# A change to a kernel

A Trainium2 kernel in raw Bass. Each change is traced through the code before it is run; then its result is given, and at the end why.

## The inputs

The reference program's inputs, by name, type and shape:

~~~text
x: float32 [2, 512, 128]
cond_256: float32 [2, 32]
L0_cond_rms_w: float32 [128]
L0_cond_wg_W: float32 [128, 8]
L0_cond_wg_b: float32 [8]
L0_cond_gg_W: float32 [32, 8]
L0_cond_gg_b: float32 [8]
L0_cond_W1: float32 [8, 128, 256]
L0_cond_b1: float32 [8, 256]
L0_cond_W2: float32 [8, 256, 256]
L0_cond_b2: float32 [8, 256]
L0_cond_W3: float32 [8, 256, 128]
L0_cond_b3: float32 [8, 128]
L0_ffn_q_w: float32 [128, 128]
L0_ffn_q_b: float32 [128]
L0_ffn_k_w: float32 [128, 64]
L0_ffn_k_b: float32 [64]
L0_ffn_v_w: float32 [128, 64]
L0_ffn_v_b: float32 [64]
L0_ffn_o_w: float32 [128, 128]
L0_ffn_o_b: float32 [128]
L0_ffn_router_w: float32 [128, 8]
L0_ffn_router_b: float32 [8]
L0_ffn_w1: float32 [8, 128, 256]
L0_ffn_b1: float32 [8, 256]
L0_ffn_w2: float32 [8, 256, 128]
L0_ffn_b2: float32 [8, 128]
L1_cond_Wqkv: float32 [384, 128]
L1_cond_bqkv: float32 [384]
L1_cond_Wout: float32 [128, 128]
L1_cond_bout: float32 [128]
L1_cond_Wc1: float32 [128, 160]
L1_cond_bc1: float32 [128]
L1_cond_Wc2: float32 [16, 128]
L1_cond_bc2: float32 [16]
L1_cond_We1: float32 [128, 32]
L1_cond_be1: float32 [128]
L1_cond_We2: float32 [128, 128]
L1_cond_be2: float32 [128]
L1_cond_ln_g: float32 [128]
L1_cond_ln_b: float32 [128]
L1_ffn_router_w: float32 [16, 128]
L1_ffn_router_b: float32 [16]
L1_ffn_w1: float32 [16, 128, 512]
L1_ffn_b1: float32 [16, 512]
L1_ffn_w2: float32 [16, 512, 128]
L1_ffn_b2: float32 [16, 128]
~~~

## The kernel

This version passes the check below. Parts that the changes do not touch are left out, as marked.

~~~python
import concourse.bass as bass
from concourse import mybir
from contextlib import ExitStack
P = 128
B, S, D = 2, 512, 128
TPB = S // P
NT = B * TPB
EA, MA = 8, 256
EB, MB = 8, 256
EC, MC = 16, 512
CAP = 160
NSLOT = EC * CAP
NST = NSLOT // P
H = 16
HPG = 4
NG = H // HPG
SL = 32
VW = 16
HD = (4, 8)
FC = MC // P
CD = 32
FI = 0.3 * 0.7
# ... lines 23 to 31 left out
def places(fields):
    at, out = 0, {}
# ... lines 34 to 39 left out
def build(nc, x_tok_d, xT_d, early_d, late_d, sel_d, wa_d, wb_d, wc_d, out_d):
    F32, F32R, BF16, U32 = mybir.dt.float32, mybir.dt.float32r, mybir.dt.bfloat16, mybir.dt.uint32
    ALU, ACT, AX = mybir.AluOpType, mybir.ActivationFunctionType, mybir.AxisListType
    ctx = ExitStack()
    with ctx:
        def sb(name, shape, dt=F32):
            return ctx.enter_context(nc.sbuf_tensor(name, shape, dt))
# ... lines 47 to 52 left out
        xT, yT = xT_yT[:, 0, :], xT_yT[:, 1, :]
        mlaT = xT
        early = sb("early", [P, EARLY_N])
        late = sb("late", [P, LATE_N])
        sel = sb("sel", [P, NG, 4, P], F32R)
        wa = sb("wa", [P, EA, 4 * MA])
        wb = sb("wb", [P, EB, 2 * MB])
        wc_late = sb("wc_late", [P, EC // 2, 2 * MC])
        wc = [wa[:, e, :] if e < EC // 2 else wc_late[:, e - EC // 2, :] for e in range(EC)]
# ... lines 62 to 74 left out
        cw = sb("cw", [P, NT, EA])
        c0 = sb("c0", [P, NT, D])
        y = c0
        work = sb("work", [P, 4608])
        moe = work[:, 0:NT * D].rearrange("p (t d) -> p t d", d=D)
        h1 = work[:, 1024:2048].rearrange("p (c s) -> p c s", c=2)
# ... lines 81 to 98 stand in the diff
        rT = sb("rT", [P, B])
        bc1c = sb("bc1c", [P, B])
        fz = sb("fz", [B, D])
        fst = sb("fst", [B, 6])
        fag = sb("fag", [B, 2])
        fsd = sb("fsd", [B, 4])
        fpT = sb("fpT", [P, B])
        fe = sb("fe", [B, S])
        faT = sb("faT", [P, TPB, B])
        coh = sb("coh", [P, TPB, H])
        coh2 = sb("coh2", [P, B, TPB, H])
        vsum = sb("vsum", [P, B, P])
        ohb = sb("ohb", [P, NT, EC], BF16)
        before_b = sb("before_b", [P, P], BF16)
        ones_b = sb("ones_b", [P, P], BF16)
        pos = sb("pos", [P, 2, NT])
        slot = sb("slot", [P, 2, NT])
        kept = sb("kept", [P, 2, NT])
        gate = sb("gate", [P, 2, NT])
# ... lines 118 to 126 stand in the diff
        got = xT_yT[:, :, :].rearrange("p k (t d) -> p k t d", d=D)
        PS = ctx.enter_context(nc.psum_tensor("PS", [P, 8, 512], F32))
        SLOTS = {"m0": (0, 1), "m1": (1, 2), "s0": (2, 4), "s1": (4, 6), "pv": (6, 7), "mi": (7, 8)}
        full = {s: sem("full_" + s) for s in SLOTS}
        taken = {s: sem("taken_" + s) for s in SLOTS}
        def ps(s):
            a, b = SLOTS[s]
            return PS[:, a, :] if b == a + 1 else PS[:, a:b, :]
        x_in, xT_in, early_in, late_in, sel_in = (sem(n) for n in ("x_in", "xT_in", "early_in", "late_in", "sel_in"))
        wa_in = [sem(f"wa_in{e}") for e in range(EA)]
        wb_in = sem("wb_in")
        wc_in = [sem(f"wc_in{q}") for q in range(4)]
# ... lines 139 to 146 left out
        H_done, L_done = sem("high_parts"), sem("low_parts")
        V_ready = sem("V_ready")
        stack_ready = sem("stack_ready")
        MP_ready, Qm_ready = sem("maxima_placed"), sem("Qm_ready")
        pv_read = sem("exps_used")
# ... lines 152 to 154 left out
        coh_z, coh_e = sem("coh_shifted"), sem("coh_expd")
# ... lines 156 to 167 left out
        def la(name):
            a, b = LATE_AT[name]
            return late[:, a:b]
        ident = ea("ident")
        filled_at = {}
        def wait_full(eng, key):
            s, n = filled_at[key]
            eng.wait_ge(full[s], n)
            return ps(s)
        def wait_taken(eng, key):
# ... lines 178 to 183 stand in the diff
            fills = {s: 0 for s in SLOTS}
            mm = nc.tensor.matmul
            def claim(key, s):
                if fills[s]:
                    pe.wait_ge(taken[s], fills[s])
                fills[s] += 1
                filled_at[key] = (s, fills[s])
                return ps(s)
            def filled(last, key):
                last.then_inc(full[filled_at[key][0]], 1)
            def transposes(key, s, tiles, n=P, k=P):
                p = claim(key, s)
                for i, t in enumerate(tiles):
                    last = nc.tensor.transpose(p[0:n, i * P:i * P + k] if k == P else p[0:n, i * k:(i + 1) * k],
                                               t, ident[0:k, 0:k])
                filled(last, key)
            def field(step):
                if step == 0:
                    pe.wait_ge(late_in, 16)
                    p = claim("field0", "mi")
                    mm(p[:, 0:B], la("we1"), ea("cond"), start=True, stop=True)
                    filled(mm(p[:, B:2 * B], la("wc1c"), ea("cond"), start=True, stop=True), "field0")
                elif step == 1:
                    pe.wait_ge(field_rT, 1)
                    p = claim("field1", "mi")
                    filled(mm(p[0:B, 0:P], rT[:, :], la("we2"), start=True, stop=True), "field1")
                elif step == 2:
# ... lines 211 to 252 left out
            def a_out(n):
# ... lines 254 to 261 left out
                filled(last, ("a3", n))
            def row_weights_bias(kind, rows):
                pe.wait_ge(cw_ready, 1 if kind == "a" else 2)
                p = claim((kind, "cwT"), "pv")
                for t in range(TPB):
                    last = nc.tensor.transpose(p[0:EA, t * P:(t + 1) * P], cw[:, t, :], ident)
                filled(last, (kind, "cwT"))
                p = claim((kind, "cwT2"), "mi")
                for t in range(TPB):
                    last = nc.tensor.transpose(p[0:EA, t * P:(t + 1) * P], cw[:, TPB + t, :], ident)
                filled(last, (kind, "cwT2"))
                for b, (key, s) in enumerate((("cwT", "pv"), ("cwT2", "mi"))):
                    wait_taken(pe, (kind, key))
                    p = claim((kind, "bias", b), s)
                    for t in range(TPB):
                        o = (b * TPB + t) * P
                        last = mm(p[:, t * P:(t + 1) * P], cwT[:, o:o + P], rows[0:EA, :], start=True, stop=True)
                    filled(last, (kind, "bias", b))
# ... lines 280 to 283 left out
                a_h1(n)
                a_out(n - 1)
                a_h2(n)
                if 3 <= n < 8:
                    field(n - 3)
            a_out(NAB - 1)
# ... lines 290 to 367 stand in the diff
                        last.then_inc(pv_read, 1)
                    else:
                        filled(last, (L, "pv", G))
# ... lines 371 to 418 stand in the diff
            p = claim("bl", "m0")
            for t in range(NT):
                last = mm(p[:, t * EB:(t + 1) * EB], mlaT[:, t * P:(t + 1) * P], la("rb_w"), start=True, stop=True)
            filled(last, "bl")
            pe.wait_ge(wb_in, 16)
            def b_h1(n):
                b, e = divmod(n, EB)
                p = claim(("b1", n), f"s{n % 2}")
                for c in range(2):
                    last = mm(p[:, c, :], wb[:, e, c * P:(c + 1) * P], mlaT[:, b * S:(b + 1) * S], start=True, stop=True)
                filled(last, ("b1", n))
            def b_out(n):
# ... lines 431 to 433 left out
                p = claim(("b2", n), "m1" if n % 2 else "m0")
                for t in range(TPB):
                    for k in range(2):
                        o = MB + k * P
                        last = mm(p[:, t * P:(t + 1) * P], hb[:, k, t * P:(t + 1) * P], wb[:, e, o:o + P],
                                  start=(k == 0), stop=(k == 1))
                filled(last, ("b2", n))
            b_h1(0)
            b_h1(1)
            row_weights_bias("b", la("b2b"))
# ... lines 444 to 448 left out
            wait_taken(pe, ("yT", B - 1))
# ... lines 450 to 467 left out
            def c_h1(e):
                if e % 4 == 0:
                    pe.wait_ge(wc_in[e // 4], 16)
# ... lines 471 to 492 left out
        def _(act):
            A = nc.scalar.activation
            def field(step):
                if step == 0:
                    p = wait_full(act, "field0")
                    A(rT[:, :], p[:, 0:B], ACT.Relu, bias=la("be1")).then_inc(field_rT, 1)
                    A(bc1c[:, :], p[:, B:2 * B], ACT.Identity, bias=la("bc1")).then_inc(taken["mi"], 1)
                elif step == 1:
                    act.wait_ge(field_var, 1)
                    A(fsd[:, 1:2], fsd[:, 0:1], ACT.Sqrt).then_inc(field_sd, 1)
                elif step == 3:
                    act.wait_ge(field_mx, 1)
                    p = wait_full(act, "field3")
                    A(fe[:, :], p[0:B, :], ACT.Exp, bias=fsd[:, 2:3], accum_out=fsd[:, 3:4]).then_inc(field_exp, 1)
            act.wait_ge(x_in, 16)
            for t in range(NT):
                last = A(moe[:, t, :], x_tok[:, t, :], ACT.Square, accum_out=ssq[:, t:t + 1])
            last.then_inc(ssq_done, 1)
            act.wait_ge(var_done, 1)
            A(rstd[:, :], ssq[:, :], ACT.Sqrt).then_inc(sd_done, 1)
            act.wait_ge(shifted, 1)
            A(pr[:, :, 0:EA], lg[:, :, 0:EA], ACT.Exp).then_inc(expd, 1)
            for n in range(NAB):
                p = wait_full(act, ("a1", n))
                e = n % EA
                for c in range(2):
                    o = EARLY_AT["b1a"][0] + 2 * e + c
                    last = A(h1[:, c, :], p[:, c, :], ACT.Relu, bias=early[:, o:o + 1])
                last.then_inc(taken["s0"], 1)
# ... lines 522 to 579 stand in the diff
            for n in range(NAB):
                p = wait_full(act, ("b1", n))
                e = n % EB
                if n >= 2:
                    wait_full(act, ("b2", n - 2))
                hb = h1 if n % 2 == 0 else h2
                for c in range(2):
                    o = LATE_AT["b1b"][0] + 2 * e + c
                    last = A(hb[:, c, :], p[:, c, :], ACT.Gelu, bias=late[:, o:o + 1])
# ... lines 589 to 591 left out
            A(gate[:, 1, :], gden[:, :], ACT.Exp).then_inc(gexp, 1)
            for q in range(1, NST // 4, 2):
                p = wait_full(act, ("pk", q))
                A(pkT[:, q * 512:(q + 1) * 512], p, ACT.Copy).then_inc(taken[filled_at[("pk", q)][0]], 1)
            for e in range(EC):
# ... lines 597 to 599 left out
                for c in range(FC):
                    o = LATE_AT["b1c"][0] + FC * e + c
                    last = A(hC[:, e % 2, c, :], p[:, c // 2, (c % 2) * CAP:(c % 2 + 1) * CAP], ACT.Gelu,
                             bias=late[:, o:o + 1])
                last.then_inc(taken[f"s{e % 2}"], 1)
            for q in range(1, NST // 4, 2):
                p = wait_full(act, ("eo", q))
                A(eo_tok[:, 4 * q:4 * q + 4, :].rearrange("p t d -> p (t d)"), p, ACT.Copy).then_inc(
                    taken[filled_at[("eo", q)][0]], 1)
        @block.vector
        def _(dve):
            V = nc.vector
            links = [0]
            def link(ins):
                links[0] += 1
                ins.then_inc(dve_chain, 1)
                dve.wait_ge(dve_chain, links[0])
# ... lines 617 to 630 left out
            def softmax8(nth):
                link(V.reduce_max(rmx[:, :], lg[:, :, 0:8], AX.X))
                V.tensor_tensor(lg[:, :, 0:8], lg[:, :, 0:8], wide(rmx[:, :], 8), ALU.subtract).then_inc(shifted, 1)
# ... lines 634 to 637 left out
            V.memset(Kp[:, :, :, :].rearrange("p a j s -> p (a j s)").bitcast(F32), 0.0).then_inc(clear0, 1)
# ... lines 639 to 644 left out
            V.tensor_scalar(wgs[:, :], ea("wg"), ea("rms"), None, ALU.mult).then_inc(gate_w_ready, 1)
            dve.wait_ge(ssq_done, 1)
            V.tensor_scalar(ssq[:, :], ssq[:, :], 1.0 / D, 1e-6, ALU.mult, ALU.add).then_inc(var_done, 1)
            p = wait_full(dve, "gb")
            pv = p[:, 0:B * EA].rearrange("p (b e) -> p b e", b=B)
            V.tensor_tensor(gbias[:, :, :], pv, ea("gg_b").unsqueeze(1).to_broadcast([P, B, EA]), ALU.add).then_inc(taken["mi"], 1)
# ... lines 651 to 655 left out
            pv = p[:, 0:NT * EA].rearrange("p (t e) -> p t e", e=EA)
            V.tensor_tensor(lg[:, :, 0:EA], pv, wide(rstd[:, :], EA), ALU.mult).then_inc(taken["m0"], 1)
            dve.wait_ge(taken["m0"], 1)
# ... lines 659 to 665 left out
            V.tensor_tensor(cw[:, :, :], cw[:, :, :], pr[:, :, 0:EA], ALU.mult).then_inc(cw_ready, 1)
# ... lines 667 to 674 left out
            def combine(kind, n, acc):
                b, e = divmod(n, 8)
                key = ("a3" if kind == "a" else "b2", n)
                p = wait_full(dve, key)
# ... lines 679 to 684 left out
                last.then_inc(taken[filled_at[key][0]], 1)
                s, k = filled_at[key]
                acc_at[kind, n] = (taken[s], k)
            def bias_rows(kind, acc, done):
                p = wait_full(dve, (kind, "cwT"))
                V.tensor_copy(cwT[:, 0:S], p[0:EA, :]).then_inc(taken["pv"], 1)
                p = wait_full(dve, (kind, "cwT2"))
                V.tensor_copy(cwT[:, S:2 * S], p[0:EA, :]).then_inc(taken["mi"], 1)
                for b, s in enumerate(("pv", "mi")):
                    p = wait_full(dve, (kind, "bias", b))
                    V.tensor_copy(acc[:, b * TPB:(b + 1) * TPB, :].rearrange("p t d -> p (t d)"), p).then_inc(taken[s], 1)
                    dve.wait_ge(taken[s], filled_at[(kind, "bias", b)][1])
            def field(step):
                if step == 1:
                    p = wait_full(dve, "field1")
                    V.tensor_tensor(fz[:, :], p[0:B, 0:P], la("be2")[0:B, :], ALU.add).then_inc(taken["mi"], 1)
# ... lines 701 to 703 left out
                    V.tensor_scalar(fsd[:, 0:1], fag[:, 1:2], 1e-5, None, ALU.add).then_inc(field_var, 1)
                elif step == 2:
                    dve.wait_ge(field_sd, 1)
                    link(V.reciprocal(fsd[:, 2:3], fsd[:, 1:2]))
                    link(V.tensor_scalar(fz[:, :], fz[:, :], fag[:, 0:1], fsd[:, 2:3], ALU.subtract, ALU.mult))
                    link(V.tensor_tensor(fz[:, :], fz[:, :], la("ln_g")[0:B, :], ALU.mult))
                    V.tensor_tensor(fz[:, :], fz[:, :], la("ln_b")[0:B, :], ALU.add).then_inc(field_fp, 1)
                    p = wait_full(dve, "field2")
                    V.tensor_copy(fpT[:, :], p[:, 0:B]).then_inc(taken["mi"], 1)
                elif step == 3:
                    p = wait_full(dve, "field3")
                    V.tensor_reduce(fsd[:, 2:3], p[0:B, :], AX.X, ALU.max, negate=True).then_inc(field_mx, 1)
                    dve.wait_ge(field_exp, 1)
                    link(V.reciprocal(fsd[:, 3:4], fsd[:, 3:4]))
                    V.tensor_scalar(fe[:, :], fe[:, :], fsd[:, 3:4], FI, ALU.mult, ALU.mult).then_inc(taken["mi"], 1)
                elif step == 4:
                    p = wait_full(dve, "field4")
                    V.tensor_copy(faT[:, :, :], p[:, 0:TPB * B].rearrange("p (t b) -> p t b", b=B)).then_inc(taken["mi"], 1)
# ... lines 722 to 728 left out
                if 3 <= n < 8:
                    field(n - 3)
            combine("a", NAB - 1, c0)
            dve.wait_ge(late_in, 16)
            V.tensor_copy(before_b[:, :], la("before")).then_inc(consts_b, 1)
# ... lines 734 to 780 stand in the diff
                    o = p.rearrange("p (t j s) -> p t j s", t=TPB, j=HPG)
                    link(V.reciprocal(rden[:, :, :], o[:, :, :, hd]))
                    if L == 1:
                        link(V.tensor_tensor(rden[:, :, :], rden[:, :, :], coh2[:, b, :, g * HPG:(g + 1) * HPG], ALU.mult))
                    if L == 0 and G == 0:
                        dve.wait_ge(zeroed, 16)
                    a = ao[:, :, :].rearrange("p t (h d) -> p t h d", d=hd)
                    for t in range(TPB):
# ... lines 789 to 827 stand in the diff
                            la("rb_b").unsqueeze(1).to_broadcast([P, NT, EB]), ALU.add).then_inc(taken["m0"], 1)
            wait_taken(dve, "bl")
            softmax8(2)
            top2(EB, pr)
            link(V.tensor_tensor(rsm[:, :], top8[:, :, 0], top8[:, :, 1], ALU.add))
            link(V.tensor_scalar(rsm[:, :], rsm[:, :], 1e-8, None, ALU.add))
            link(V.reciprocal(rsm[:, :], rsm[:, :]))
            link(V.tensor_tensor(cw[:, :, :], oh[:, 0, :, 0:EB], oh[:, 1, :, 0:EB], ALU.add))
            link(V.tensor_tensor(cw[:, :, :], cw[:, :, :], pr[:, :, 0:EB], ALU.mult))
            V.tensor_tensor(cw[:, :, :], cw[:, :, :], wide(rsm[:, :], EB), ALU.mult).then_inc(cw_ready, 1)
# ... lines 838 to 842 left out
            link(V.scalar_tensor_tensor(moe[:, :, :], moe[:, :, :], 0.3, c0[:, :, :], ALU.mult, ALU.add))
            V.tensor_tensor(x1[:, :, :], moe[:, :, :], x_tok[:, :, :], ALU.add).then_inc(x1_ready, 1)
            V.memset(vaug[:, :, :, :, HD[1]:HD[1] + 1], 1.0)
            attention(1)
            p = wait_full(dve, "cl")
            V.tensor_tensor(lg[:, :, :], p[:, 0:NT * EC].rearrange("p (t e) -> p t e", e=EC),
                            la("rc_b").unsqueeze(1).to_broadcast([P, NT, EC]), ALU.add).then_inc(taken["m0"], 1)
            wait_taken(dve, "cl")
            top2(EC, lg)
            V.tensor_tensor(ohb[:, :, :], oh[:, 0, :, :], oh[:, 1, :, :], ALU.add).then_inc(ohb_ready, 1)
            V.tensor_tensor(gden[:, :], top8[:, :, 1], top8[:, :, 0], ALU.subtract).then_inc(gdiff, 1)
            p = wait_full(dve, "count").rearrange("p (t e) -> p t e", e=EC)[:, 0:NT, :]
            link(V.tensor_tensor(lg[:, :, :], oh[:, 0, :, :], p, ALU.mult))
            V.tensor_tensor(pr[:, :, :], oh[:, 1, :, :], p, ALU.mult).then_inc(taken["m1"], 1)
# ... lines 857 to 876 left out
            for k in range(2):
                last = V.tensor_tensor(gate[:, k, :], gate[:, k, :], gden[:, :], ALU.mult)
            link(last)
            for q in range(0, NST // 4, 2):
                p = wait_full(dve, ("pk", q))
                V.tensor_copy(pkT[:, q * 512:(q + 1) * 512], p).then_inc(taken[filled_at[("pk", q)][0]], 1)
            for e in range(EC):
                p = wait_full(dve, ("c2", e))
                o = LATE_AT["b2c"][0] + e
                V.tensor_scalar(eoT[:, e * CAP:(e + 1) * CAP], p[:, 0:CAP], late[:, o:o + 1], None, ALU.add).then_inc(
                    taken[filled_at[("c2", e)][0]], 1)
            for q in range(0, NST // 4, 2):
                p = wait_full(dve, ("eo", q))
                V.tensor_copy(eo_tok[:, 4 * q:4 * q + 4, :].rearrange("p t d -> p (t d)"), p).then_inc(
                    taken[filled_at[("eo", q)][0]], 1)
            for t in range(NT):
                dve.wait_ge(got_in, 16 * 2 * NT) if t == 0 else None
                link(V.scalar_tensor_tensor(x1[:, t, :], got[:, 0, t, :], gate[:, 0, t:t + 1], x1[:, t, :], ALU.mult, ALU.add))
                last = V.scalar_tensor_tensor(x1[:, t, :], got[:, 1, t, :], gate[:, 1, t:t + 1], x1[:, t, :], ALU.mult, ALU.add)
            last.then_inc(out_ready, 1)
        @block.sync
        def _(sp):
            sp.dma_start(early[:, :], early_d).then_inc(early_in, 16)
            sp.dma_start(x_tok[:, :, :], x_tok_d).then_inc(x_in, 16)
            sp.dma_start(xT[:, :], xT_d).then_inc(xT_in, 16)
            for e in range(EA):
                sp.dma_start(wa[:, e, :], wa_d[:, e, :]).then_inc(wa_in[e], 16)
            sp.dma_start(late[:, :], late_d).then_inc(late_in, 16)
            sp.wait_ge(zero_ready, 1)
# ... lines 906 to 916 stand in the diff
                wait_taken(sp, ("eo", q))
            sp.dma_start(expert_d.rearrange("(t p) d -> p t d", p=P), eo_tok).then_inc(eo_out, 16)
            sp.wait_ge(out_ready, 1)
            sp.dma_start(out_d, x1[:, :, :]).then_inc(out_done, 16)
            sp.wait_ge(out_done, 16)
        @block.gpsimd
        def _(pool):
            pool.dma_start(sel[:, :, :, :].rearrange("p g w s -> p (g w s)"), sel_d[:, 0, :]).then_inc(sel_in, 16)
            wait_full(pool, (0, "stack", B * NG - 1, 1))
            pool.dma_start(sel[:, :, :, :].rearrange("p g w s -> p (g w s)"), sel_d[:, 1, :]).then_inc(sel_in, 16)
            pool.wait_ge(zeroed, 16)
            pool.wait_ge(put_ready, 1)
            for t in range(NT):
                for k in range(2):
                    pool.indirect_dma_start(out=packed_d, out_offset=bass.IndirectOffsetOnAxis(ap=put_at[:, k, t:t + 1], axis=0),
                                            in_=y[:, t, :], in_offset=None, bounds_check=NSLOT - 1,
# ... lines 933 to 940 left out
def kernel(**inputs):
# ... lines 942 to 970 left out
    minus = np.zeros((P, 1), f4)
# ... lines 972 to 990 left out
    sel = np.zeros((P, 2, NG, 4, P), f4)
    for L in range(2):
# ... lines 993 to 1022 left out
~~~

## The check

Each version is built for the chip and then run in the instruction-level simulator with its race detector on. The run must end, and the outputs must be finite and agree with the reference within bounds. A version can fail by a data race, a semaphore race, a deadlock, NaN or inf, wrong values, a read of memory that it has not written, or a refusal by the build. The simulator fills memory that was never written with NaN and refuses most reads of bytes that still belong to an earlier tile.

## Change 1, to the kernel above

~~~diff
--- before.py
+++ after.py
@@ -81,18 +81,20 @@
         h2 = work[:, 2048:3072].rearrange("p (c s) -> p c s", c=2)
         cwT = work[0:EA, 3072:4096]
         OT, aoT, tT = work[:, 3072:3584], work[:, 3584:4096], work[:, 4096:4608]
-        cT = sb("cT", [P, S])
         qH = sb("qH", [P, S], F32R)
         qL = sb("qL", [P, S], F32R)
         kH = sb("kH", [P, S], F32R)
         kL = sb("kL", [P, S], F32R)
-        vaug = sb("vaug", [P, 2, TPB, H, VW])
-        Kp = sb("Kp", [P, 2, HPG, S], F32R)
-        Qs = sb("Qs", [P, 2, S], F32R)
+        NV = B * TPB * H * VW
+        v_c = sb("v_c", [P, NV + S])
+        vaug = v_c[:, 0:NV].rearrange("p (b t h v) -> p b t h v", b=B, t=TPB, h=H)
+        cT = v_c[:, NV:NV + S]
+        Kp = sb("Kp", [P, 3, HPG, S], F32R)
+        Qs = sb("Qs", [P, 3, S], F32R)
         Qm = sb("Qm", [P, 2, S], F32R)
-        mx = sb("mx", [P, TPB, HPG])
+        mx = sb("mx", [P, 2, TPB, HPG])
         MP = sb("MP", [P, TPB, HPG, SL], F32R)
-        E4 = sb("E4", [P, 4, 2, S])
+        E4 = wc_late[:, 0:4, :].rearrange("p a (b c) -> p a b c", b=2)
         rden = sb("rden", [P, TPB, HPG])
         ao = sb("ao", [P, TPB, P])
         x1 = x_tok
@@ -118,9 +120,8 @@
         gden = sb("gden", [P, NT])
         put_at = sb("put_at", [P, 2, NT], U32)
         get_at = sb("get_at", [P, 2, NT], U32)
-        flat = E4[:, :, :, :].rearrange("p a b c -> p (a b c)")
-        pk_tok = flat[:, 0:NST * D].rearrange("p (t d) -> p t d", d=D)
-        eoT = flat[:, 0:NSLOT]
+        pk_tok = wb[:, :, :].rearrange("p e n -> p (e n)")[:, 0:NST * D].rearrange("p (t d) -> p t d", d=D)
+        eoT = v_c[:, :]
         pkT = work[:, 0:NSLOT]
         hC = work[:, NSLOT:NSLOT + 2 * FC * CAP].rearrange("p (a c n) -> p a c n", a=2, c=FC)
         eo_tok = wb[:, :, :].rearrange("p e n -> p (e n)")[:, 0:NST * D].rearrange("p (t d) -> p t d", d=D)
@@ -178,6 +179,33 @@
             s, n = filled_at[key]
             eng.wait_ge(taken[s], n)
         NAB = B * EA
+        NGB = B * NG
+        STEPS = NGB * TPB
+        def jobs(L, i):
+            G, kt = divmod(i, TPB)
+            out = []
+            if kt == 0 and G + 2 < NGB:
+                out += [("stackK", G + 2)]
+            if kt == 1 and G + 2 < NGB:
+                out += [("stackK2", G + 2)]
+            if kt == 2:
+                out += [("turn", G - 1)] * (G > 0) + [("stackQ", G + 2)] * (G + 2 < NGB)
+            if kt == 3 and G + 1 < NGB:
+                out += [("maxT", G + 1)]
+            extra = {2: [("cT", 1)], 3: [("v", 1)], 6: [("qk", 1, 0)]}, \
+                {1: [("cT", 1)], 2: [("v", 1)], 3: [("tanh", 1)], 4: [("coh", 1)], 5: [("vsum", 1)],
+                 6: [("qk", 1, 0)], 7: [("qk", 1, 1)]}
+            out += extra[L].get(i, [])
+            after = NG * TPB + 3
+            if i == after:
+                out += [("aoT", 0)]
+            if i == after + 1:
+                out += [("proj", 0)]
+            return out
+        def first_jobs(L):
+            return [("cT", 0)] + [("qk", 0, k) for k in range(1 + L)] + [("v", 0)] + \
+                [("tanh", 0), ("coh", 0), ("vsum", 0)] * L + \
+                [(k, G) for G in range(2) for k in ("stackK", "stackK2", "stackQ")]
         block = ctx.enter_context(nc.Block())
         @block.tensor
         def _(pe):
@@ -290,78 +318,83 @@
             def attention(L):
                 hd = HD[L]
                 src = c0 if L == 0 else x1
-                def prep(b):
+                def cT_(b):
                     if L == 0:
                         wait_taken(pe, ("a3", (b + 1) * EA - 1))
                     else:
                         pe.wait_ge(x1_ready, 1)
                     transposes((L, "cT", b), "mi", [src[:, b * TPB + t, :] for t in range(TPB)])
+                def qk(b, i):
                     wait_taken(pe, (L, "cT", b))
-                    for i, w in enumerate([la("wqk0")] if L == 0 else [la("wq1"), la("wk1")]):
-                        p = claim((L, "qk", b, i), "mi")
-                        filled(mm(p, w, cT[:, :], start=True, stop=True), (L, "qk", b, i))
+                    w = la("wqk0") if L == 0 else la(("wq1", "wk1")[i])
+                    filled(mm(claim((L, "qk", b, i), "mi"), w, cT, start=True, stop=True), (L, "qk", b, i))
+                def v(b):
+                    wait_taken(pe, (L, "cT", b))
                     p = claim((L, "v", b), "mi")
                     for t in range(TPB):
                         last = mm(p[:, t * P:t * P + H * hd], cT[:, t * P:(t + 1) * P], la("wv0" if L == 0 else "wv1"),
                                   start=True, stop=True)
                     filled(last, (L, "v", b))
-                    if L == 1:
-                        p = claim(("tanh", b), "mi")
-                        filled(mm(p, la("wc1x"), cT[:, :], start=True, stop=True), ("tanh", b))
-                        wait_taken(pe, ("tanh", b))
-                        p = claim(("coh", b), "mi")
-                        for t in range(TPB):
-                            last = mm(p[:, t * H:(t + 1) * H], tT[:, t * P:(t + 1) * P], la("wc2"), start=True, stop=True)
-                        filled(last, ("coh", b))
-                        wait_taken(pe, (L, "v", b))
-                        p = claim(("vsum", b), "mi")
-                        for t in range(TPB):
-                            last = mm(p[:, 0:P], la("ones"), vaug[:, b, t, :, 0:hd], start=(t == 0), stop=(t == TPB - 1))
-                        filled(last, ("vsum", b))
-                def stacks(G):
+                def tanh(b):
+                    filled(mm(claim(("tanh", b), "mi"), la("wc1x"), cT, start=True, stop=True), ("tanh", b))
+                def coh_(b):
+                    wait_taken(pe, ("tanh", b))
+                    p = claim(("coh", b), "mi")
+                    for t in range(TPB):
+                        last = mm(p[:, t * H:(t + 1) * H], tT[:, t * P:(t + 1) * P], la("wc2"), start=True, stop=True)
+                    filled(last, ("coh", b))
+                def vsum_(b):
+                    wait_taken(pe, (L, "v", b))
+                    p = claim(("vsum", b), "mi")
+                    for t in range(TPB):
+                        last = mm(p[:, 0:P], la("ones"), vaug[:, b, t, :, 0:hd], start=(t == 0), stop=(t == TPB - 1))
+                    filled(last, ("vsum", b))
+                def stack(G, i):
                     b, g = divmod(G, NG)
                     wait_taken(pe, (L, "qk", b, L))
-                    for i, (hi, lo) in enumerate(((kH, kL), (qH, qL)) if L else ((qH, qL), (qH, qL))):
-                        w = 2 if i == 0 else 0
-                        key = (L, "stack", G, i)
-                        p = claim(key, "mi")
-                        mm(p, sel[:, g, w, :], hi[:, :], start=True, stop=False)
-                        filled(mm(p, sel[:, g, w + 1, :], lo[:, :], start=False, stop=True), key)
-                def maxima(G, qt):
-                    if qt == 0:
+                    hi, lo = ((kH, kL), (qH, qL))[i] if L else (qH, qL)
+                    w = (2, 0)[i]
+                    key = (L, "stack", G, i)
+                    p = claim(key, "mi")
+                    mm(p, sel[:, g, w, :], hi[:, :], start=True, stop=False)
+                    filled(mm(p, sel[:, g, w + 1, :], lo[:, :], start=False, stop=True), key)
+                def maxima(m, half):
+                    G, qt = divmod(m, TPB)
+                    if G >= NGB:
+                        return
+                    if qt == 0 and half == 0:
                         wait_taken(pe, (L, "stack", G, 1))
-                    for j in range(HPG):
-                        s = "m1" if j % 2 else "m0"
-                        p = claim((L, "max", G, qt, j), s)
-                        filled(mm(p, Qs[:, G % 2, qt * P:(qt + 1) * P], Kp[:, G % 2, j, :], start=True, stop=True),
+                    for j in (2 * half, 2 * half + 1):
+                        p = claim((L, "max", G, qt, j), "m1" if j % 2 else "m0")
+                        filled(mm(p, Qs[:, G % 3, qt * P:(qt + 1) * P], Kp[:, G % 3, j, :], start=True, stop=True),
                                (L, "max", G, qt, j))
                 def place_maxima(G):
-                    pe.wait_ge(MP_ready, L * B * NG + G + 1)
+                    pe.wait_ge(MP_ready, L * NGB + G + 1)
                     p = claim((L, "mT", G), "mi")
                     for qt in range(TPB):
                         last = mm(p[:, qt * P:(qt + 1) * P], MP[:, qt, :, :].rearrange("p j s -> p (j s)"), ident_r[:, :],
                                   start=True, stop=True)
                     filled(last, (L, "mT", G))
-                def scores(G, kt):
-                    if kt == 0:
+                def scores(i, jp):
+                    G, kt = divmod(i, TPB)
+                    if kt == 0 and jp == 0:
                         wait_taken(pe, (L, "mT", G))
-                    for jp in range(2):
-                        s = f"s{jp}"
-                        p = claim((L, "s", G, kt, jp), s)
-                        for j in range(2):
-                            last = mm(p[:, j, :], Kp[:, G % 2, 2 * jp + j, kt * P:(kt + 1) * P], Qm[:, G % 2, :],
-                                      start=True, stop=True)
-                        filled(last, (L, "s", G, kt, jp))
-                def values(G, kt):
+                    p = claim((L, "s", i, jp), f"s{jp}")
+                    for j in range(2):
+                        last = mm(p[:, j, :], Kp[:, G % 3, 2 * jp + j, kt * P:(kt + 1) * P], Qm[:, G % 2, :],
+                                  start=True, stop=True)
+                    filled(last, (L, "s", i, jp))
+                def values(i):
+                    G, kt = divmod(i, TPB)
                     b, g = divmod(G, NG)
                     if kt == 0:
                         claim((L, "pv", G), "pv")
                         wait_taken(pe, (L, "v", b))
                     p = ps("pv")
                     for jp in range(2):
-                        wait_taken(pe, (L, "s", G, kt, jp))
+                        wait_taken(pe, (L, "s", i, jp))
                     for j in range(HPG):
-                        r = 2 * (kt % 2) + j // 2
+                        r = 2 * (i % 2) + j // 2
                         last = mm(p[SL * j:SL * j + VW, :], vaug[:, b, kt, g * HPG + j, :], E4[:, r, j % 2, :],
                                   start=(kt == 0), stop=(kt == TPB - 1), tile_position=(0, SL * j))
                     if kt < TPB - 1:
@@ -371,48 +404,52 @@
                 def turn(G):
                     wait_taken(pe, (L, "pv", G))
                     transposes((L, "o", G), "mi", [OT[:, q * P:(q + 1) * P] for q in range(TPB)])
-                def post(b):
+                def aoT_(b):
                     if L == 0:
                         wait_taken(pe, (L, "o", (b + 1) * NG - 1))
                     else:
                         pe.wait_ge(ao_ready, b + 1)
                     transposes((L, "aoT", b), "mi", [ao[:, q, :] for q in range(TPB)])
+                def proj(b):
                     wait_taken(pe, (L, "aoT", b))
                     if L == 0:
-                        p = claim(("mla", b), "mi")
-                        filled(mm(p, la("wo0"), aoT[:, :], start=True, stop=True), ("mla", b))
+                        filled(mm(claim(("mla", b), "mi"), la("wo0"), aoT, start=True, stop=True), ("mla", b))
                     else:
-                        p = claim(("yT", b), "mi")
-                        filled(mm(p, la("wout"), aoT[:, :], start=True, stop=True), ("yT", b))
+                        filled(mm(claim(("yT", b), "mi"), la("wout"), aoT, start=True, stop=True), ("yT", b))
                         p = claim(("y", b), "mi")
                         for t in range(TPB):
                             last = mm(p[:, t * P:(t + 1) * P], aoT[:, t * P:(t + 1) * P], la("wout"), start=True, stop=True)
                         filled(last, ("y", b))
-                NGB = B * NG
-                prep(0)
-                pe.wait_ge(sel_in, 16 * (L + 1))
-                stacks(0)
-                for qt in range(TPB):
-                    maxima(0, qt)
-                for G in range(NGB):
-                    if G + 1 < NGB:
-                        if (G + 1) % NG == 0:
-                            prep((G + 1) // NG)
-                        stacks(G + 1)
-                    place_maxima(G)
-                    if G:
-                        turn(G - 1)
-                        if G % NG == 0:
-                            post(G // NG - 1)
-                    for kt in range(TPB):
-                        scores(G, kt)
-                        if kt:
-                            values(G, kt - 1)
-                        if G + 1 < NGB:
-                            maxima(G + 1, kt)
-                    values(G, TPB - 1)
+                def job(name, *at):
+                    if name == "stackK":
+                        stack(at[0], 0)
+                    elif name == "stackQ":
+                        stack(at[0], 1)
+                    elif name != "stackK2":
+                        {"cT": cT_, "qk": qk, "v": v, "tanh": tanh, "coh": coh_, "vsum": vsum_, "turn": turn,
+                         "maxT": place_maxima, "aoT": aoT_, "proj": proj}[name](*at)
+                for k in first_jobs(L):
+                    if k[0] == "stackK" and k[1] == 0:
+                        pe.wait_ge(sel_in, 16 * (L + 1))
+                    job(*k)
+                for m in range(TPB + 1):
+                    maxima(m, 0)
+                    if m == TPB:
+                        job("maxT", 0)
+                    maxima(m, 1)
+                for i in range(STEPS):
+                    scores(i, 0)
+                    maxima(i + TPB + 1, 0)
+                    scores(i, 1)
+                    for k in jobs(L, i):
+                        job(*k)
+                    if i:
+                        values(i - 1)
+                    maxima(i + TPB + 1, 1)
+                values(STEPS - 1)
                 turn(NGB - 1)
-                post(B - 1)
+                aoT_(B - 1)
+                proj(B - 1)
             pe.wait_ge(consts_r, 1)
             attention(0)
             wait_taken(pe, ("mla", B - 1))
@@ -522,58 +559,69 @@
                 if 3 <= n < 8:
                     field(n - 3)
             def attention(L):
-                def prep(b):
+                def cT_(b):
                     p = wait_full(act, (L, "cT", b))
-                    A(cT[:, :], p, ACT.Copy).then_inc(taken["mi"], 1)
-                    for i in range(1 + L):
-                        p = wait_full(act, (L, "qk", b, i))
-                        hi = kH if i else qH
-                        A(hi[:, :], p, ACT.Identity, bias=la(("bqk0",) [0] if L == 0 else ("bq1", "bk1")[i])).then_inc(H_done, 1)
-                    if L == 1:
-                        p = wait_full(act, ("tanh", b))
-                        A(tT[:, :], p, ACT.Tanh, bias=bc1c[:, b:b + 1]).then_inc(taken["mi"], 1)
-                        wait_taken(act, ("coh", b))
-                        A(coh[:, :, :], coh2[:, b, :, :], ACT.Exp, scale=-1.0).then_inc(coh_e, 1)
-                def stacks(G):
+                    A(cT, p, ACT.Copy).then_inc(taken["mi"], 1)
+                def qk(b, i):
+                    p = wait_full(act, (L, "qk", b, i))
+                    hi = kH if i else qH
+                    A(hi[:, :], p, ACT.Identity, bias=la("bqk0" if L == 0 else ("bq1", "bk1")[i])).then_inc(H_done, 1)
+                def tanh(b):
+                    p = wait_full(act, ("tanh", b))
+                    A(tT, p, ACT.Tanh, bias=bc1c[:, b:b + 1]).then_inc(taken["mi"], 1)
+                def coh_(b):
+                    wait_taken(act, ("coh", b))
+                    A(coh[:, :, :], coh2[:, b, :, :], ACT.Exp, scale=-1.0).then_inc(coh_e, 1)
+                def stackK(G, half):
                     p = wait_full(act, (L, "stack", G, 0))
-                    for j in range(HPG):
+                    for j in (2 * half, 2 * half + 1):
                         r = slice(SL * j, SL * (j + 1))
-                        last = A(Kp[r, G % 2, j, :], p[r, :], ACT.Identity, bias=la("minus")[r, :])
-                    last.then_inc(taken["mi"], 1)
+                        last = A(Kp[r, G % 3, j, :], p[r, :], ACT.Identity, bias=la("minus")[r, :])
+                    if half:
+                        last.then_inc(taken["mi"], 1)
+                def stackQ(G):
                     p = wait_full(act, (L, "stack", G, 1))
-                    A(Qs[:, G % 2, :], p, ACT.Copy).then_inc(taken["mi"], 1)
-                def exps(G, kt):
-                    if kt >= 2:
-                        act.wait_ge(pv_read, (L * B * NG + G) * (TPB - 1) + kt - 1)
-                    for jp in range(2):
-                        p = wait_full(act, (L, "s", G, kt, jp))
-                        A(E4[:, 2 * (kt % 2) + jp, :, :], p, ACT.Exp, scale=float(HD[L]) ** -0.5).then_inc(taken[f"s{jp}"], 1)
-                NGB = B * NG
-                prep(0)
+                    A(Qs[:, G % 3, :], p, ACT.Copy).then_inc(taken["mi"], 1)
+                def exps(i, jp):
+                    G, kt = divmod(i, TPB)
+                    if jp == 0 and kt != 1 and i:
+                        Gu, ku = divmod(i - 2, TPB)
+                        act.wait_ge(pv_read, (L * NGB + Gu) * (TPB - 1) + ku + 1)
+                    p = wait_full(act, (L, "s", i, jp))
+                    A(E4[:, 2 * (i % 2) + jp, :, :], p, ACT.Exp, scale=float(HD[L]) ** -0.5).then_inc(taken[f"s{jp}"], 1)
+                def take_values(G):
+                    p = wait_full(act, (L, "pv", G))
+                    A(OT, p, ACT.Copy).then_inc(taken["pv"], 1)
+                def aoT_(b):
+                    p = wait_full(act, (L, "aoT", b))
+                    A(aoT, p, ACT.Copy).then_inc(taken["mi"], 1)
+                def proj(b):
+                    if L == 0:
+                        p = wait_full(act, ("mla", b))
+                        A(mlaT[:, b * S:(b + 1) * S], p, ACT.Identity, bias=la("bo0")).then_inc(taken["mi"], 1)
+                    else:
+                        p = wait_full(act, ("yT", b))
+                        A(yT[:, b * S:(b + 1) * S], p, ACT.Identity, bias=la("bout_col")).then_inc(taken["mi"], 1)
+                def job(name, *at):
+                    if name in ("stackK", "stackK2"):
+                        stackK(at[0], int(name == "stackK2"))
+                    elif name in ("cT", "qk", "tanh", "coh", "stackQ", "aoT", "proj"):
+                        {"cT": cT_, "qk": qk, "tanh": tanh, "coh": coh_, "stackQ": stackQ, "aoT": aoT_,
+                         "proj": proj}[name](*at)
                 if L == 0:
                     act.wait_ge(clear0, 1)
-                stacks(0)
-                for G in range(NGB):
-                    if G + 1 < NGB:
-                        if (G + 1) % NG == 0:
-                            prep((G + 1) // NG)
-                        stacks(G + 1)
-                    if G and G % NG == 0:
-                        post(L, G // NG - 1)
-                    for kt in range(TPB):
-                        exps(G, kt)
-                    p = wait_full(act, (L, "pv", G))
-                    A(OT[:, :], p, ACT.Copy).then_inc(taken["pv"], 1)
-                post(L, B - 1)
-            def post(L, b):
-                p = wait_full(act, (L, "aoT", b))
-                A(aoT[:, :], p, ACT.Copy).then_inc(taken["mi"], 1)
-                if L == 0:
-                    p = wait_full(act, ("mla", b))
-                    A(mlaT[:, b * S:(b + 1) * S], p, ACT.Identity, bias=la("bo0")).then_inc(taken["mi"], 1)
-                else:
-                    p = wait_full(act, ("yT", b))
-                    A(yT[:, b * S:(b + 1) * S], p, ACT.Identity, bias=la("bout_col")).then_inc(taken["mi"], 1)
+                for k in first_jobs(L):
+                    job(*k)
+                for i in range(STEPS):
+                    exps(i, 0)
+                    exps(i, 1)
+                    if i and i % TPB == 0:
+                        take_values(i // TPB - 1)
+                    for k in jobs(L, i):
+                        job(*k)
+                take_values(NGB - 1)
+                aoT_(B - 1)
+                proj(B - 1)
             attention(0)
             act.wait_ge(shifted, 2)
             A(pr[:, :, 0:EB], lg[:, :, 0:EB], ACT.Exp).then_inc(expd, 1)
@@ -734,47 +782,48 @@
             V.tensor_copy(ones_b[:, :], la("ones")).then_inc(consts_b, 1)
             def attention(L):
                 hd = HD[L]
-                def prep(b):
-                    for i in range(1 + L):
-                        p = wait_full(dve, (L, "qk", b, i))
-                        dve.wait_ge(H_done, (b + 1) if L == 0 else B + 2 * b + i + 1)
-                        hi, lo = (kH, kL) if i else (qH, qL)
-                        bias = la("bqk0" if L == 0 else ("bq1", "bk1")[i])
-                        V.scalar_tensor_tensor(lo[:, :], p, bias, hi[:, :], ALU.add, ALU.subtract).then_inc(taken["mi"], 1)
-                        wait_taken(dve, (L, "qk", b, i))
+                def qk(b, i):
+                    p = wait_full(dve, (L, "qk", b, i))
+                    dve.wait_ge(H_done, (b + 1) if L == 0 else B + 2 * b + i + 1)
+                    hi, lo = (kH, kL) if i else (qH, qL)
+                    bias = la("bqk0" if L == 0 else ("bq1", "bk1")[i])
+                    V.scalar_tensor_tensor(lo[:, :], p, bias, hi[:, :], ALU.add, ALU.subtract).then_inc(taken["mi"], 1)
+                def v(b):
                     p = wait_full(dve, (L, "v", b))
                     pvv = p.rearrange("p (t c) -> p t c", t=TPB)[:, :, 0:H * hd]
                     for t in range(TPB):
                         last = V.tensor_tensor(vaug[:, b, t, :, 0:hd], pvv[:, t, :].rearrange("p (h d) -> p h d", d=hd),
                                                la("bv0" if L == 0 else "bv1").rearrange("p (h d) -> p h d", d=hd), ALU.add)
                     last.then_inc(taken["mi"], 1)
-                    wait_taken(dve, (L, "v", b))
-                    if L == 1:
-                        p = wait_full(dve, ("coh", b))
-                        V.tensor_tensor(coh2[:, b, :, :], p[:, 0:TPB * H].rearrange("p (t h) -> p t h", h=H),
-                                        la("bc2").unsqueeze(1).to_broadcast([P, TPB, H]), ALU.add).then_inc(taken["mi"], 1)
-                        wait_taken(dve, ("coh", b))
-                        p = wait_full(dve, ("vsum", b))
-                        V.tensor_copy(vsum[:, b, :], p[:, 0:P]).then_inc(taken["mi"], 1)
-                        dve.wait_ge(coh_e, b + 1)
-                        link(V.tensor_scalar(coh[:, :, :], coh[:, :, :], 1.0, None, ALU.add))
-                        link(V.reciprocal(coh[:, :, :], coh[:, :, :]))
-                        link(V.tensor_scalar(coh2[:, b, :, :], coh[:, :, :], 1e-8, None, ALU.add))
-                        link(V.reciprocal(coh2[:, b, :, :], coh2[:, b, :, :]))
-                        link(V.scalar_tensor_tensor(coh2[:, b, :, :], coh[:, :, :], 1.0 - FI, coh2[:, b, :, :], ALU.mult, ALU.mult))
-                def maxima(G, qt):
-                    for j in range(HPG):
-                        p = wait_full(dve, (L, "max", G, qt, j))
-                        V.reduce_max(mx[:, qt, j:j + 1], p, AX.X).then_inc(taken[filled_at[(L, "max", G, qt, j)][0]], 1)
+                def coh_(b):
+                    p = wait_full(dve, ("coh", b))
+                    V.tensor_tensor(coh2[:, b, :, :], p[:, 0:TPB * H].rearrange("p (t h) -> p t h", h=H),
+                                    la("bc2").unsqueeze(1).to_broadcast([P, TPB, H]), ALU.add).then_inc(taken["mi"], 1)
+                def vsum_(b):
+                    p = wait_full(dve, ("vsum", b))
+                    V.tensor_copy(vsum[:, b, :], p[:, 0:P]).then_inc(taken["mi"], 1)
+                    dve.wait_ge(coh_e, b + 1)
+                    link(V.tensor_scalar(coh[:, :, :], coh[:, :, :], 1.0, None, ALU.add))
+                    link(V.reciprocal(coh[:, :, :], coh[:, :, :]))
+                    link(V.tensor_scalar(coh2[:, b, :, :], coh[:, :, :], 1e-8, None, ALU.add))
+                    link(V.reciprocal(coh2[:, b, :, :], coh2[:, b, :, :]))
+                    link(V.scalar_tensor_tensor(coh2[:, b, :, :], coh[:, :, :], 1.0 - FI, coh2[:, b, :, :], ALU.mult, ALU.mult))
+                def maxima(m, half):
+                    G, qt = divmod(m, TPB)
+                    if G >= NGB:
+                        return
+                    for j in (2 * half, 2 * half + 1):
+                        key = (L, "max", G, qt, j)
+                        p = wait_full(dve, key)
+                        V.reduce_max(mx[:, G % 2, qt, j:j + 1], p, AX.X).then_inc(taken[filled_at[key][0]], 1)
                 def place(G):
                     for j in (HPG - 2, HPG - 1):
                         wait_taken(dve, (L, "max", G, TPB - 1, j))
-                    link(V.tensor_copy(MP[:, :, :, 0], mx[:, :, :]))
-                    V.tensor_tensor(MP[:, :, :, 1], mx[:, :, :], MP[:, :, :, 0], ALU.subtract).then_inc(MP_ready, 1)
+                    link(V.tensor_copy(MP[:, :, :, 0], mx[:, G % 2, :, :]))
+                    V.tensor_tensor(MP[:, :, :, 1], mx[:, G % 2, :, :], MP[:, :, :, 0], ALU.subtract).then_inc(MP_ready, 1)
                 def put_maxima(G):
                     p = wait_full(dve, (L, "mT", G))
-                    V.tensor_tensor(Qm[:, G % 2, :], p, Qs[:, G % 2, :], ALU.add).then_inc(taken["mi"], 1)
-                    wait_taken(dve, (L, "mT", G))
+                    V.tensor_tensor(Qm[:, G % 2, :], p, Qs[:, G % 3, :], ALU.add).then_inc(taken["mi"], 1)
                 def norm(G):
                     b, g = divmod(G, NG)
                     p = wait_full(dve, (L, "o", G))
@@ -789,39 +838,42 @@
                         last = V.tensor_tensor(a[:, t, g * HPG:(g + 1) * HPG, :], o[:, t, :, 0:hd], wide(rden[:, t, :], hd),
                                                ALU.mult)
                     last.then_inc(taken["mi"], 1)
-                    wait_taken(dve, (L, "o", G))
-                def post(b):
+                def aoT_(b):
                     if L == 1:
+                        wait_taken(dve, (L, "o", (b + 1) * NG - 1))
                         for t in range(TPB):
                             last = V.scalar_tensor_tensor(ao[:, t, :], vsum[:, b, :], faT[:, t, b:b + 1], ao[:, t, :],
                                                           ALU.mult, ALU.add)
                         last.then_inc(ao_ready, 1)
+                def proj(b):
+                    if L == 1:
                         p = wait_full(dve, ("y", b))
                         V.tensor_tensor(y[:, b * TPB:(b + 1) * TPB, :], p.rearrange("p (t d) -> p t d", t=TPB),
                                         la("bout").unsqueeze(1).to_broadcast([P, TPB, D]), ALU.add).then_inc(taken["mi"], 1)
-                NGB = B * NG
-                prep(0)
-                for qt in range(TPB):
-                    maxima(0, qt)
+                def job(name, *at):
+                    if name in ("qk", "v", "coh", "vsum", "turn", "maxT", "aoT", "proj"):
+                        {"qk": qk, "v": v, "coh": coh_, "vsum": vsum_, "turn": norm, "maxT": put_maxima, "aoT": aoT_,
+                         "proj": proj}[name](*at)
+                for k in first_jobs(L):
+                    job(*k)
+                for m in range(TPB):
+                    maxima(m, 0)
+                    maxima(m, 1)
                 place(0)
-                for G in range(NGB):
-                    if G + 1 < NGB and (G + 1) % NG == 0:
-                        prep1 = (G + 1) // NG
-                        if L == 0:
-                            prep(prep1)
-                        else:
-                            prep(prep1)
-                    put_maxima(G)
-                    if G:
-                        norm(G - 1)
-                        if G % NG == 0:
-                            post(G // NG - 1)
-                    if G + 1 < NGB:
-                        for kt in range(TPB):
-                            maxima(G + 1, kt)
+                maxima(TPB, 0)
+                put_maxima(0)
+                maxima(TPB, 1)
+                for i in range(STEPS):
+                    G, kt = divmod(i, TPB)
+                    if kt == TPB - 1 and G + 1 < NGB:
                         place(G + 1)
+                    maxima(i + TPB + 1, 0)
+                    for k in jobs(L, i):
+                        job(*k)
+                    maxima(i + TPB + 1, 1)
                 norm(NGB - 1)
-                post(B - 1)
+                aoT_(B - 1)
+                proj(B - 1)
             attention(0)
             p = wait_full(dve, "bl")
             V.tensor_tensor(lg[:, :, 0:EB], p[:, 0:NT * EB].rearrange("p (t e) -> p t e", e=EB),
@@ -906,11 +958,12 @@
             sp.dma_start(packed_d.rearrange("(p r) d -> p (r d)", p=P).rearrange("p (a n) -> p a n", n=512),
                          ao[:, :, :].rearrange("p t d -> p (t d)").unsqueeze(1).to_broadcast([P, NSLOT // P * D // 512, 512])).then_inc(zeroed, 16)
             sp.dma_start(wb[:, :, :], wb_d).then_inc(wb_in, 16)
-            for q in (2, 3):
-                sp.dma_start(wc_late[:, 4 * q - 8:4 * q - 4, :], wc_d[:, 4 * q:4 * q + 4, :]).then_inc(wc_in[q], 16)
             wait_taken(sp, ("a3", NAB - 1))
             for q in (0, 1):
                 sp.dma_start(wa[:, 4 * q:4 * q + 4, :], wc_d[:, 4 * q:4 * q + 4, :]).then_inc(wc_in[q], 16)
+            wait_taken(sp, (1, "pv", B * NG - 1))
+            for q in (2, 3):
+                sp.dma_start(wc_late[:, 4 * q - 8:4 * q - 4, :], wc_d[:, 4 * q:4 * q + 4, :]).then_inc(wc_in[q], 16)
             sp.wait_ge(putted, 16 * 2 * NT)
             sp.dma_start(pk_tok, packed_d.rearrange("(t p) d -> p t d", p=P)).then_inc(pk_in, 16)
             for q in range(NST // 4):
~~~

### Trace

1. The diff, hunk by hunk.
- Buffers: `cT` and `vaug` become views of `v_c` (2048 + 512 floats). `Kp` and `Qs` go from 2 to 3 slots and `mx` to 2. `E4` becomes a view of `wc_late[:, 0:4, :]`.
- `pk_tok` moves into `wb`, and `eoT` into `v_c`.
- New `jobs(L, i)` and `first_jobs(L)` give PE, ACT and DVE a shared order of the fills of PSUM slot "mi" (bank 7).
- PE: `prep`, `stacks` and `post` are cut into jobs; the main loop runs over `STEPS` = 32 steps. Maxima run five steps ahead.
- ACT: `stackK` is done in halves, `exps(i, jp)` takes a global step, and `take_values` is moved after the next step's exps.
- DVE: the same split; several `wait_taken` after "mi" reads are removed.
- SP: the loads of `wc_late` move behind `wait_taken(sp, (1, "pv", B * NG - 1))`.

2. Sizes. `NV` = 2·4·16·16 = 2048, so `v_c` has 2560 columns, equal to `NSLOT`; `eoT` fits exactly. `E4` is 4 × 1024 floats viewed as 4 × 2 × 512. `pk_tok` needs 20·128 = 2560 of `wb`'s 4096 floats. Per partition, the removed `E4` frees 16 KiB and `Kp` plus `Qs` add 10 KiB, so space shrinks.

3. Does the `wc_late` load overwrite live exps? The last reader of `E4` is `values(31)` of layer 1, which fills `(1, "pv", 7)`. ACT increments `taken["pv"]` only after `wait_full` on that key, and SP waits for that increment before the DMA. That orders them.

4. Is `wb` free for `pk_tok`? SP first waits `putted`, which follows `put_ready`; some lines between are left out. The b-phase matmuls are consumed by DVE's `combine` before attention 1. The later write of `eo_tok` over the same bytes follows `wait_full(("eo", q))`, behind the PE transposes of `pk_tok`. No fault is visible in the printed lines.

5. `Kp` with three slots. At step 4G, ACT writes slot (G+2)%3 = (G-1)%3. It first waits full of `(L, "stack", G + 2, 0)`, which PE issues after `scores(4G-1)`. The Trainium skill's TensorE page states that matmuls start and complete in program order, so the old reads are over. `Qs` is also read by DVE's `put_maxima(G-1)`; that read increments `taken["mi"]`, which every later "mi" claim waits for. Both hold.

6. `E4` reuse. `exps(i, 0)` waits for `values(i-2)`. For i = 2 the count is 0·3+0+1 = 1; for i = 4 it is 3. For kt = 1 there is no `pv_read`, but `take_values` one step earlier waited for that group's last fill. At layer 1, i = 0 follows `take_values(7)` of layer 0. This closes.

7. `Qm`, `mx`, `MP`. `put_maxima(G+1)` at step 4G+3 writes the slot of G-1, whose scores precede the awaited "mT" fill. `mx` for G+2 is written while `place(G+1)` uses the other slot. `place(G+1)` follows `put_maxima(G)`, which waited for the matmuls that read `MP`. The removed `wait_taken` after `norm` is covered for `aoT_` by its own new `wait_taken(dve, (L, "o", ...))`.

8. Do the serialised "mi" claims ever wait on a consumer that stands behind PE? The rule is in `claim`: `if fills[s]: pe.wait_ge(taken[s], fills[s])`. Every "mi" fill must be consumed before the next claim. The consumer of a stackK fill increments only in its second half: `if half: last.then_inc(taken["mi"], 1)`. That half is job "stackK2", listed at kt == 1, one step after PE's fill at kt == 0. On PE "stackK2" does nothing. So no other "mi" fill may follow stackK within a kt == 0 step.

9. Early steps of layer 0. i = 0: jobs are [stackK 2]; alone. i = 1: [stackK2 2]; PE issues nothing there, and ACT frees "mi" after `exps(1, *)`. i = 2: [stackQ 2, cT 1]; ACT frees stackQ after `exps(2, *)`, whose scores PE has already issued. i = 3: [maxT 1, v 1], both consumed by DVE. i = 4: [stackK 3], alone, since layer 0's extras have keys 2, 3 and 6. i = 6: [turn 0, stackQ 3, qk 1 0]; the qk overwrite of `qH` stands behind the last b = 0 stack. These run.

10. The middle of layer 0: `after` = 4·4+3 = 19. At i = 19, G = 4, kt = 3: [maxT 5, aoT 0]; DVE frees the first, ACT the second. At i = 20, G = 5, kt = 0: `G + 2 < NGB` is 7 < 8, so stackK 7 is listed, and `i == after + 1` adds proj 0. The list is [("stackK", 7), ("proj", 0)].

11. Run i = 20 by hand.
- PE issues `scores(20, 0)`, `maxima(25, 0)`, `scores(20, 1)`, then `stack(7, 0)`, which claims and fills "mi".
- PE goes to `proj(0)`: `wait_taken(pe, (L, "aoT", 0))` is met, then `claim(("mla", 0), "mi")` waits for the taken count of stack 7's first fill.
- ACT runs `exps(20, 0)` and `exps(20, 1)`, then `take_values(4)`, because 20 % 4 == 0. That waits full of `(0, "pv", 4)`, which `values(19)` completes. PE issues `values(19)` after the jobs of step 20, so behind the blocked claim. ACT stops.
- Even without `take_values`, ACT's stackK job at 20 is only the half `stackK(7, 0)` with no increment. The increment is at i = 21, behind `exps(21, 0)`, which needs PE's `scores(21, 0)`.

12. Could anything else raise `taken["mi"]` to that count? DVE's jobs at i = 20 are proj, which does nothing for L = 0, and stackK, which DVE skips. Each earlier fill has one increment, already counted in the awaited total. PE's `values` cannot help, as PE itself is stopped before reaching it. No engine can free the bank.

13. Layer 1 repeats the shape: at i = 4 the list is [("stackK", 3), ("coh", 1)], and PE's `coh_` claims "mi" before ACT reaches stackK2 at i = 5. It is never reached, because layer 0 stops first.

14. Weighing. The buffer moves and the rotated slots are ordered by printed waits. The cycle in steps 10 and 11 does not depend on timing: PE waits for ACT's second half of stackK, and ACT waits for `values(19)` and later scores behind PE's wait. A deadlock in attention 0 at step 20 is expected on every schedule.

Verdict before the run: it deadlocks (chance of passing: 3 in 100).

### Result

The version deadlocked.

~~~text
DeadlockException: Deadlock detected!
simulate(): machine quiescent with 29 timeline(s) still parked — deadlock:
  core 0 I-1042: parked on SemWait { wait: SyncWait { sync_type: semaphore, id: 111, ant_name: Some("taken_mi"), wait_mode: sem_ge_imm, wait_value: Some(40), wait_reg: None }, receive_overhead_ns: 29 }
  core 0 I-2997: parked on SemWait { wait: SyncWait { sync_type: semaphore, id: 104, ant_name: Some("full_pv"), wait_mode: sem_ge_imm, wait_value: Some(7), wait_reg: None }, receive_overhead_ns: 8 }
[cut]
~~~

## Trying a fix

Steps 8, 10 and 11 found this fault. `taken_mi` at 40 is PE's claim for `("mla", 0)` behind stack 7's first fill; `full_pv` at 7 is ACT's `take_values(4)`: two earlier fills plus five groups. Step 13 has the twin, `coh` at 4. Both jobs must leave kt == 0.

~~~diff
--- before.py
+++ after.py
@@ -194,5 +194,5 @@
                 out += [("maxT", G + 1)]
             extra = {2: [("cT", 1)], 3: [("v", 1)], 6: [("qk", 1, 0)]}, \
-                {1: [("cT", 1)], 2: [("v", 1)], 3: [("tanh", 1)], 4: [("coh", 1)], 5: [("vsum", 1)],
+                {1: [("cT", 1)], 2: [("v", 1)], 3: [("tanh", 1)], 5: [("coh", 1), ("vsum", 1)],
                  6: [("qk", 1, 0)], 7: [("qk", 1, 1)]}
             out += extra[L].get(i, [])
@@ -200,5 +200,5 @@
             if i == after:
                 out += [("aoT", 0)]
-            if i == after + 1:
+            if i == after + 2:
                 out += [("proj", 0)]
             return out
~~~

At steps 5 and 21 the list starts with `stackK2`, which ACT reaches behind exps whose scores PE has already issued, so the next "mi" claim is met. DVE's `vsum_` waits for ACT's `coh_` of the same step, which needs nothing later from PE. `proj(0)` still precedes the next write of `aoT`. Counts follow from `filled_at` and no space changes. Left-out lines and the never-reached layer 1 schedule remain the risk, a modest one. Chance of passing: 88 in 100.

The patched version passed the check.

The pass confirms that both layers now run to the end in the simulator; the patched version was not run on a chip. Neither hunk was run alone. The patch cures the cycle, and places `proj` and `coh` one step later. "Both jobs must leave kt == 0" is too strong for `coh`: DVE frees it, so by the printed order listing it ahead of `stackK` at step 4 would also do; that was not run. No other printed list has the pairing.

## Why change 1 failed

The deciding rule is the code's own, in `claim`: `pe.wait_ge(taken[s], fills[s])` lets a fill start only when all earlier fills of its slot are released. Before the change, ACT's `stacks` wrote all four `Kp` slices and released the fill at once, ahead of that group's exps. A chip would hang too: the Trainium skill's page on debugging hangs lists an unsatisfiable set of semaphore waits as a cause. A chip was not run.

The trace in hindsight. The forecast was right. Steps 8, 10 and 11 decided it, and they hold: the half-step release, the list [("stackK", 7), ("proj", 0)], and `values(19)` behind the blocked claim. Step 4 rests partly on left-out lines: the `combine` calls of the b phase and the transposes of `pk_tok`. The layer 1 pairing in step 13 is real by the same code but was not run; the patched version lacks it, as "coh" stands at 5. That version keeps the rest of change 1, so its pass also supports steps 3 to 7 in the simulator.

To carry over. When one consumer's release of a shared PSUM slot is split across two steps, list every fill of that slot between the two halves, at each step where optional jobs join, and check whether the engine that would wait still owes the releasing engine a result that it needs before its second half.
